# Normalized graph aggregation with residual and layer norm, then top-2 routed experts

A Trainium2 kernel in raw Bass, and a series of changes to it. Each change is traced through the code, then its result is given.

The kernel adds the adjacency matrix and its transpose, scales by node degree, and multiplies by the node rows with split high and low parts that accumulate in PSUM. Eleven row tiles are then given their residual, normalized, turned and routed: the tensor engine computes router logits and ranks, and the vector engine picks two experts for each token. A last loop of 29 slot tiles gathers token rows by indirect DMA, runs the two expert products with a Gelu between them, scales by the gate and scatters the result with an accumulating DMA. Each engine runs its own instruction stream over double buffers, with a few peeled steps before most loops. Between the streams, only counting semaphores order who writes and who reads each buffer and PSUM bank.

## The inputs

The reference program's inputs, by name, type and shape:

~~~text
x: float32 [1354, 512]
adj: float32 [1354, 1354]
L0_ffn_router_w: float32 [512, 8]
L0_ffn_router_b: float32 [8]
L0_ffn_W1: float32 [8, 512, 256]
L0_ffn_b1: float32 [8, 256]
L0_ffn_W2: float32 [8, 256, 512]
L0_ffn_b2: float32 [8, 512]
~~~

## The kernel

This version passes the check below. Parts that the changes do not touch are left out, as marked.

~~~python
from contextlib import ExitStack
import concourse.bass as bass
from concourse import mybir
F32 = mybir.dt.float32
F32R = mybir.dt.float32r
F16 = mybir.dt.float16
BF16 = mybir.dt.bfloat16
I32 = mybir.dt.int32
U32 = mybir.dt.uint32
ALU = mybir.AluOpType
ACT = mybir.ActivationFunctionType
AX_X = mybir.AxisListType.X
ds = bass.ds
P = 128
N = 1354
D = 512
E = 8
FE = 256
TOP = 2
EPS = 1e-5
TILES = -(-N // P)
NP = TILES * P
DC = D // P
FC = FE // P
LAST = N - (TILES - 1) * P
SLOT_TILES = (TOP * N + E * (P - 1)) // P
ROW = D + E
STREAM = 7
KEEP = TILES - STREAM
GROUPS = (7, TILES - 7)
SC = STREAM * P
KC = KEEP * P
CHUNK = 512
W2_CHUNK = E * DC * FE // CHUNK
CHUNKS = W2_CHUNK + E * FC * D // CHUNK
EARLY = 22
ZERO_STORES = 16 * (1 + -(-(N + P) // P))
OUT_ROWS = N + P
def build(nc, x_rows, adj_rows, adjt_rows, adjt_cols, weights, router_w, router_b, b1, b2, out):
    with ExitStack() as ctx:
        base = -(-nc.sbuf_base // 32) * 32
        def at(name, offset, shape, dt):
            return nc.alloc_sbuf_tensor_at(name, shape, dt, offset=base + offset)
        def sem(name):
            return ctx.enter_context(nc.semaphore(name))
        def sems(name, n=2):
            return [sem(f"{name}{i}") for i in range(n)]
        ARENA = 212800
        ctx.enter_context(nc.sbuf_tensor("arena", [P, ARENA // 4], F32))
# ... lines 50 to 66 left out
        ZB = 110592
# ... lines 68 to 71 left out
        AB = 155648
        RB = 4 * NP
        a_row = [at(f"a_row{u}", AB + RB * u, [P, NP], F32) for u in range(2)]
        at_row = [at(f"at_row{u}", AB + RB * (2 + u), [P, NP], F32) for u in range(2)]
        sum_row = [at(f"sum_row{u}", AB + RB * (4 + u), [P, NP], F32) for u in range(2)]
        col = [at(f"col{u}", AB + RB * u, [P, NP], F32) for u in range(2)]
        col_hi = [at(f"col_hi{u}", AB + RB * (2 + u), [P, NP], F32R) for u in range(2)]
        col_lo = [at(f"col_lo{u}", AB + RB * (4 + u), [P, NP], F32R) for u in range(2)]
        o = AB
        def slot_buffer(name, cols, dt):
            nonlocal o
            both = [at(f"{name}{u}", o + 4 * cols * u, [P, cols], dt) for u in range(2)]
            o += 8 * cols
            return both
# ... lines 86 to 91 left out
        ht_lo = slot_buffer("ht_lo", FE, F32R)
        y_sum = slot_buffer("y_sum", D, F32)
        y_out = slot_buffer("y_out", D, F32)
        def tail(name, shape, dt, advance=True):
            nonlocal o
            t = at(name, o, shape, dt)
            if advance:
                size = 2 if dt == F16 else 4
                for n in shape[1:]:
                    size *= n
                o += -(-size // 32) * 32
            assert o <= AB + 6 * RB
            return t
        slot_token = tail("slot_token", [P, TILES * TOP, SLOT_TILES], F16)
        start_sel = tail("start_sel", [P, TILES * TOP, E], F32, advance=False)
        over_j = tail("over_j", [1, SLOT_TILES, E], F32)
        size_before = tail("size_before", [P, E, E], F32)
        token_0 = tail("token_0", [P, SLOT_TILES], F32)
        empty = tail("empty", [P, SLOT_TILES], F32)
        from_row = tail("from_row", [P, SLOT_TILES], U32)
        to_row = tail("to_row", [P, SLOT_TILES], U32)
        expert_f = tail("expert_f", [1, SLOT_TILES], F32)
        expert_of = tail("expert_of", [1, SLOT_TILES], I32)
        slot_gate = tail("slot_gate", [P, SLOT_TILES], F32)
        tile_of = tail("tile_of", [P, TILES * TOP], F32)
        total_i = tail("total_i", [P, E], I32)
        size_i = tail("size_i", [P, E], I32)
        size = tail("size", [P, E], F32)
        first = tail("first", [P, E], F32)
        end = tail("end", [P, E], F32)
        o = AB + 6 * RB
        def small(name, shape, dt=F32):
            nonlocal o
            size = {F32: 4, F32R: 4, I32: 4, U32: 4, F16: 2, BF16: 2}[dt]
            for n in shape[1:]:
                size *= n
            t = at(name, o, shape, dt)
            o += -(-size // 32) * 32
            assert o <= ARENA
            return t
        chunk = [small(f"chunk{u}", [P, CHUNK]) for u in range(2)]
        x1 = [small(f"x1{u}", [P, D]) for u in range(2)]
        row = [small(f"row{u}", [P, D]) for u in range(2)]
        zeros = at("zeros", o, [P, D], F32)
        slot_in_tile = small("slot_in_tile", [P, TILES * TOP, P], F16)
        ident = small("ident", [P, P])
        before = small("before", [P, P], BF16)
        ones = small("ones", [P, P], BF16)
        iota_p = small("iota_p", [P, P], F16)
        rb = small("rb", [P, E])
        rw = small("rw", [P, DC, E])
        places_left = small("places_left", [P, E])
        iota_j = small("iota_j", [P, SLOT_TILES])
        earlier = small("earlier", [P, E, E])
        token_1 = small("token_1", [P, TILES])
        real = small("real", [P, TILES])
        dump = small("dump", [P, 1])
        half = small("half", [P, 2])
        half_dinv = small("half_dinv", [P, TILES])
        chosen = small("chosen", [P, TILES, TOP, E])
        count = small("count", [P, TILES, E], BF16)
        tile_rank = small("tile_rank", [P, TILES * TOP])
        logits_all = small("logits_all", [P, TILES, E])
        gates = small("gates", [P, TILES, E])
        G = GROUPS[0]
        probs = small("probs", [P, G, E])
        marks = small("marks", [P, G, E])
        ranks = small("ranks", [P, G * TOP, E])
        top = small("top", [P, TOP, G])
        first_of = small("first_of", [P, G])
        inv_sum = small("inv_sum", [P, G])
        rank = small("rank", [P, G * TOP])
        rank_i = small("rank_i", [P, G * TOP], I32)
        in_tile = small("in_tile", [P, G * TOP])
        stats = small("stats", [P, 6])
        mv = [small(f"mv{u}", [P, 2]) for u in range(2)]
        pow_in = [small(f"pow_in{u}", [P, 2]) for u in range(2)]
        pow_out = [small(f"pow_out{u}", [P, 2]) for u in range(2)]
        from_now = [small(f"from_now{u}", [P, 1], U32) for u in range(2)]
        to_now = [small(f"to_now{u}", [P, 1], U32) for u in range(2)]
        bank = [ctx.enter_context(nc.psum_tensor(f"bank{b}", [P, 512], F32)) for b in range(8)]
        z_bank = [bank[i] if i < STREAM else bank[(7, 0, 1, 2)[i - STREAM]] for i in range(TILES)]
        x1_bank = [bank[3], bank[4]]
        turn_bank = bank[5]
        logits = bank[6][:, 0:E]
        rank_ps = bank[7][:, 0:GROUPS[0] * E]
        total_ps = bank[6][:, 0:E]
        token_ps = bank[5][:, 0:SLOT_TILES]
        xt_bank, h_bank, ht_bank, y_bank = bank[0:2], bank[2:4], bank[4:6], bank[6:8]
        rows_dram = nc.dram_tensor("rows_dram", [NP, ROW], F32, kind="Internal").ap()
        odd_dram = nc.dram_tensor("odd_dram", [OUT_ROWS, D], F32, kind="Internal").ap()
        zeros_ready = sem("zeros_ready")
        consts = sem("consts")
        small_in = sem("small_in")
        adj_in = sems("adj_in")
        power_ready = sem("power_ready")
        scale_ready = sem("scale_ready")
        sum_ready = sem("sum_ready")
        half_ready = sem("half_ready")
        y_ready = sem("y_ready")
        stream_hi_ready = sem("stream_hi_ready")
        keep_hi_ready = sem("keep_hi_ready")
        y_hi_ready = sem("y_hi_ready")
        stream_lo_ready = sem("stream_lo_ready")
        keep_lo_ready = sem("keep_lo_ready")
        y_lo_ready = sem("y_lo_ready")
        stream_used = sem("stream_used")
        z_done = sem("z_done")
        z_hi_ready = sem("z_hi_ready")
# ... lines 201 to 234 left out
        to_set = sem("to_set")
        gathered = sems("gathered")
        xt_done = sem("xt_done")
        xt_hi_ready = sem("xt_hi_ready")
        xt_lo_ready = sem("xt_lo_ready")
        gate_ready = sem("gate_ready")
        h_done = sem("h_done")
        h_sum_ready = sem("h_sum_ready")
        h_ready = sem("h_ready")
        ht_done = sem("ht_done")
        ht_hi_ready = sem("ht_hi_ready")
        ht_lo_ready = sem("ht_lo_ready")
        y_done = sem("y_done")
        y_sum_ready = sem("y_sum_ready")
        y_out_ready = sem("y_out_ready")
        added = sems("added")
        summed = sem("summed")
        dve_step = sem("dve_step")
        dve_passed = sem("dve_passed")
        pool_passed = sem("pool_passed")
        pool_step = sem("pool_step")
        def over(eng, count, peeled, looped, step):
            def straight(n):
                step(n, n % 2, n // 2 + 1)
            for n in range(peeled):
                straight(n)
            with eng.Fori(0, looped // 2) as turn:
                for v in range(2):
                    n = peeled + v
                    step(turn * 2 + n, n % 2, turn + n // 2 + 1)
            for n in range(peeled + looped, count):
                straight(n)
        def over_tiles(eng, step):
            over(eng, TILES, 3, TILES - 3, step)
        def over_slots(eng, step):
            over(eng, SLOT_TILES + 3, 5, (SLOT_TILES - 5) // 2 * 2, step)
        def works(n, lag):
            return not isinstance(n, int) or 0 <= n - lag < SLOT_TILES
        def w1(part, e, c):
            return part[:, :, :].rearrange("p n c -> p (n c)")[:, ds(e * (DC * FE) + c * FE, FE)]
        def w2(part, e, c):
            return part[:, :, :].rearrange("p n c -> p (n c)")[
                :, ds(e * (FC * D) + (W2_CHUNK * CHUNK + c * D), D)]
        block = ctx.enter_context(nc.Block())
        @block.sync
        def _(sp):
            def load_rows(k, u, use):
                if not isinstance(k, int) or k >= 2:
                    sp.wait_ge(sum_ready, k - 1)
                sp.dma_start(x_rows_in[:, ds(k, 1), :].rearrange("p k c -> p (k c)"),
                             x_rows[ds(k * P, P), :]).then_inc(adj_in[u], 16)
                sp.dma_start(a_row[u][:, :], adj_rows[ds(k * P, P), :]).then_inc(adj_in[u], 16)
                sp.dma_start(at_row[u][:, :], adjt_rows[ds(k * P, P), :]).then_inc(adj_in[u], 16)
            over_tiles(sp, load_rows)
            def load_col(i, u):
                sp.dma_start(col[u][:, :], adjt_cols[ds(i * P, P), :]).then_inc(col_in[u], 16)
            def load_x(i, u):
                sp.dma_start(x1[u][:, :], x_rows[ds(i * P, P), :]).then_inc(x_in[u], 16)
            def load_chunk(c, u):
                if not isinstance(c, int) or c >= 2:
                    sp.wait_ge(chunk_lo_ready, c - 1)
                sp.dma_start(chunk[u][:, :], weights[ds(c * P, P), :]).then_inc(chunk_in[u], 16)
# ... lines 297 to 307 left out
            def store_gates(g):
                a, b = sum(GROUPS[:g]), sum(GROUPS[:g + 1])
                sp.wait_ge(gates_ready, g + 1)
                sp.dma_start(rows_dram[a * P:b * P, D:ROW].rearrange("(i p) e -> p i e", p=P),
                             gates[:, a:b, :]).then_inc(gates_stored, 16)
            def store_tile(i, u, rows=P):
                sp.wait_ge(x1_ready, i + 1)
                sp.dma_start(out[ds(i * P, rows), :], x1[u][0:rows, :]).then_inc(x1_stored[u], 16)
                sp.wait_ge(xn_ready, i + 1)
                sp.dma_start(rows_dram[ds(i * P, P), 0:D], row[u][:, :]).then_inc(row_stored[u], 16)
            def serve_tile(i, u, use):
                sp.wait_ge(col_lo_ready, i + 1)
                sp.wait_ge(col_lo2_ready, i + 1)
                load_col(i + 2, u)
                load_chunk(i * 2, 0)
                load_chunk(i * 2 + 1, 1)
                store_tile(i, u)
                sp.wait_ge(x1_stored[u], 16 * use)
                load_x(i + 2, u)
            over(sp, TILES - 2, 3, TILES - 5, serve_tile)
            for i in range(TILES - 2, TILES):
                load_chunk(2 * i, 0)
                load_chunk(2 * i + 1, 1)
                store_tile(i, i % 2, P if i < TILES - 1 else LAST)
                if i == TILES - 2:
                    store_gates(0)
            with sp.Fori(0, (CHUNKS - EARLY) // 2) as t:
                load_chunk(t * 2 + EARLY, 0)
                load_chunk(t * 2 + (EARLY + 1), 1)
# ... lines 337 to 341 left out
        def _(pool):
# ... lines 343 to 351 left out
            pool.iota(places_left[:, :], pattern=[[-1, E]], base=E, channel_multiplier=0,
                      allow_small_or_imprecise_dtypes=True).then_inc(pool_step, 1)
            pool.iota(iota_j[:, :], pattern=[[1, SLOT_TILES]], base=0, channel_multiplier=0,
                      allow_small_or_imprecise_dtypes=True).then_inc(pool_step, 1)
            pool.iota(token_1[:, :], pattern=[[P, TILES]], base=1, channel_multiplier=1,
# ... lines 357 to 360 left out
            OWN = 12
# ... lines 362 to 370 left out
            pool.affine_select(out=real[:, :], in_=real[:, :], compare_op=ALU.is_ge, fill=0.0,
                               base=N - 1, pattern=[[-P, TILES]], channel_multiplier=-1).then_inc(consts, 1)
            def rows(k, u, use):
                before_tile = k * 2 + OWN
                pool.wait_ge(power_ready, k + 1)
# ... lines 376 to 393 left out
            def split_col(i, u):
                pool.wait_ge(col_hi_ready, i + 1)
                pool.tensor_tensor(col_lo[u][:, NP // 2:], col[u][:, NP // 2:],
                                   col_hi[u][:, NP // 2:].bitcast(F32), ALU.subtract).then_inc(col_lo_ready, 1)
            def split_chunk(c, u):
                pool.wait_ge(chunk_hi_ready, c + 1)
                pool.tensor_tensor(w_lo[:, ds(c, 1), :].rearrange("p k c -> p (k c)"), chunk[u][:, :],
                                   w_hi[:, ds(c, 1), :].rearrange("p k c -> p (k c)").bitcast(F32),
                                   ALU.subtract).then_inc(chunk_lo_ready, 1)
            def power(i, u):
                pool.wait_ge(var_ready, i + 1)
                pool.tensor_tensor(pow_out[u][:, 0:1], pow_in[u][:, 0:1], half[:, 0:1],
                                   ALU.pow).then_inc(rstd_ready, 1)
# ... lines 407 to 409 left out
            split_col(1, 1)
            pool.wait_ge(z_done, KEEP)
            def serve_tile(i, u, use, more=True):
                power(i, u)
                if more:
                    split_col(i + 2, u)
                split_chunk(i * 2, 0)
                split_chunk(i * 2 + 1, 1)
            over(pool, TILES - 2, 3, TILES - 5, serve_tile)
            for i in range(TILES - 2, TILES):
                serve_tile(i, i % 2, None, False)
            pool.wait_ge(col_used, TILES)
            with pool.Fori(0, (CHUNKS - EARLY) // 2) as t:
                split_chunk(t * 2 + EARLY, 0)
                split_chunk(t * 2 + (EARLY + 1), 1)
            pool.wait_ge(zeros_stored, ZERO_STORES)
            pool.wait_ge(index_ready, 2)
            pool.wait_ge(gates_stored, 32)
            for u in range(2):
                pool.wait_ge(row_stored[u], 16 * ((TILES - u + 1) // 2))
                pool.wait_ge(x1_stored[u], 16 * ((TILES - u + 1) // 2))
            def slots(n, u, use):
                if works(n, 0):
                    if not isinstance(n, int) or n >= 2:
                        pool.wait_ge(xt_done, n - 1)
                        pool.wait_ge(gate_ready, n - 1)
                    pool.tensor_copy(from_now[u][:, :], from_row[:, ds(n, 1)]).then_inc(from_set, 1)
                    pool.wait_ge(from_set, n + 1)
                    pool.sem_inc(pool_passed, 1)
                    pool.indirect_dma_start(xg[u][:, :], None, rows_dram,
                                            bass.IndirectOffsetOnAxis(ap=from_now[u][:, :], axis=0)
                                            ).then_inc(gathered[u], 16)
                if works(n, 6):
                    if not isinstance(n, int) or n >= 8:
                        pool.wait_ge(added[u], 16 * (use - 4))
                    pool.tensor_copy(to_now[u][:, :], to_row[:, ds(n - 6, 1)]).then_inc(to_set, 1)
                    pool.wait_ge(y_out_ready, n - 5)
                    pool.wait_ge(to_set, n - 5)
                    pool.sem_inc(pool_passed, 1)
                    pool.indirect_dma_start(odd_dram if u else out,
                                            bass.IndirectOffsetOnAxis(ap=to_now[u][:, :], axis=0),
                                            y_out[u][:, :], None, compute_op=ALU.add).then_inc(added[u], 16)
            over(pool, SLOT_TILES + 6, 9, (SLOT_TILES - 9) // 2 * 2, slots)
            for u in range(2):
                pool.wait_ge(added[u], 16 * ((SLOT_TILES - u + 1) // 2))
            pool.dma_start(out[0:N, :], odd_dram[0:N, :], accum_op=ALU.add, max_dma_last_dim=16 * D).then_inc(summed, 16)
            pool.wait_ge(summed, 16)
        @block.scalar
        def _(act):
            def rows(k, u, use):
                act.wait_ge(sum_ready, k + 1)
                if not isinstance(k, int) or k >= 2:
                    act.wait_ge(stream_used, k - 1)
                act.activation(stream_hi[u][:, :], sum_row[u][:, 0:SC], ACT.Copy).then_inc(stream_hi_ready, 1)
                act.activation(keep_hi[:, ds(k, 1), :].rearrange("p k c -> p (k c)"), sum_row[u][:, SC:NP],
                               ACT.Copy).then_inc(keep_hi_ready, 1)
                act.wait_ge(y_ready, k + 1)
                act.activation(y_hi[:, ds(k, 1), :].rearrange("p k c -> p (k c)"), y_row[u][:, :],
                               ACT.Copy).then_inc(y_hi_ready, 1)
            over_tiles(act, rows)
            def split_col(i, u, use):
                act.wait_ge(col_in[u], 16 * use)
                if not isinstance(i, int) or i >= 2:
                    act.wait_ge(col_used, i - 1)
                act.activation(col_hi[u][:, :], col[u][:, :], ACT.Copy).then_inc(col_hi_ready, 1)
            def split_chunk(c, u, use):
                act.wait_ge(chunk_in[u], 16 * use)
                act.activation(w_hi[:, ds(c, 1), :].rearrange("p k c -> p (k c)"), chunk[u][:, :],
                               ACT.Copy).then_inc(chunk_hi_ready, 1)
            act.wait_ge(sum_ready, TILES)
            split_col(0, 0, 1)
# ... lines 481 to 483 left out
            for i in range(TILES):
                if i >= STREAM:
                    act.wait_ge(z_done, i + 1 - STREAM)
                act.activation(z_hi[:, i, :], z_bank[i][:, :], ACT.Copy,
                               scale=half_dinv[:, i:i + 1]).then_inc(z_hi_ready, 1)
            def serve_tile(i, u, use, more=True):
                if more:
                    split_col(i + 2, u, use + 1)
                act.wait_ge(turned, i + 1)
                act.activation(xn_t[:, :, :].rearrange("p c q -> p (c q)"), turn_bank[:, :],
                               ACT.Copy).then_inc(xn_t_ready, 1)
                split_chunk(i * 2, 0, i + 1)
                split_chunk(i * 2 + 1, 1, i + 1)
            def exponentials(g):
                act.wait_ge(shifted, g + 1)
                act.activation(probs[:, 0:GROUPS[g], :], probs[:, 0:GROUPS[g], :], ACT.Exp).then_inc(exp_ready, 1)
            over(act, TILES - 2, 3, TILES - 5, serve_tile)
            exponentials(0)
            for i in range(TILES - 2, TILES):
                serve_tile(i, i % 2, i // 2 + 1, False)
            exponentials(1)
            with act.Fori(0, (CHUNKS - EARLY) // 2) as t:
                split_chunk(t * 2 + EARLY, 0, t + (EARLY // 2 + 1))
                split_chunk(t * 2 + (EARLY + 1), 1, t + (EARLY // 2 + 1))
            def slots(n, u, use):
                v = 1 - u
                if works(n, 0):
                    act.wait_ge(xt_done, n + 1)
                    if not isinstance(n, int) or n >= 2:
                        act.wait_ge(h_done, n - 1)
                    act.activation(xt_hi[u][:, :], xt_bank[u][:, :], ACT.Copy).then_inc(xt_hi_ready, 1)
                if works(n, 1):
                    act.wait_ge(h_sum_ready, n)
                    if not isinstance(n, int) or n >= 3:
                        act.wait_ge(ht_done, n - 2)
                    act.activation(h_act[v][:, :], h_sum[v][:, :], ACT.Gelu).then_inc(h_ready, 1)
                if works(n, 2):
                    act.wait_ge(ht_done, n - 1)
                    if not isinstance(n, int) or n >= 4:
                        act.wait_ge(y_done, n - 3)
                    act.activation(ht_hi[u][:, :], ht_bank[u][:, 0:FE], ACT.Copy).then_inc(ht_hi_ready, 1)
                if works(n, 3):
                    act.wait_ge(y_sum_ready, n - 2)
                    if not isinstance(n, int) or n >= 5:
                        act.wait_ge(added[v], 16 * (use - 3 + u))
                    act.activation(y_out[v][:, :], y_sum[v][:, :], ACT.Copy,
                                   scale=slot_gate[:, ds(n - 3, 1)]).then_inc(y_out_ready, 1)
            over_slots(act, slots)
        @block.tensor
        def _(pe):
            def product(ps, hi, lo, rhs_hi, rhs_lo, start, stop):
                pe.matmul(ps, lo, rhs_hi, start=start, stop=False, skip_group_check=True)
                pe.matmul(ps, hi, rhs_lo, start=False, stop=False, skip_group_check=True)
                return pe.matmul(ps, hi, rhs_hi, start=False, stop=stop, skip_group_check=True)
            def y_at(part, k):
                return part[:, ds(k, 1), :].rearrange("p k c -> p (k c)")
            def rows(k, u, use):
                pe.wait_ge(y_lo_ready, k + 1)
                pe.wait_ge(stream_lo_ready, k + 1)
                for i in range(STREAM):
                    last = product(bank[i][:, :], stream_hi[u][:, i * P:(i + 1) * P],
                                   stream_lo[u][:, i * P:(i + 1) * P], y_at(y_hi, k), y_at(y_lo, k),
                                   isinstance(k, int) and k == 0, True)
                last.then_inc(stream_used, 1)
            over_tiles(pe, rows)
            pe.wait_ge(keep_lo_ready, TILES)
            for i in range(KEEP):
                if i:
                    pe.wait_ge(z_lo_ready, i)
# ... lines 553 to 556 left out
                last.then_inc(z_done, 1)
            def turn(i, u):
                pe.wait_ge(xn_ready, i + 1)
                if not isinstance(i, int) or i >= 1:
                    pe.wait_ge(xn_t_ready, i)
                for c in range(DC):
                    last = pe.transpose(turn_bank[:, c * P:(c + 1) * P], row[u][:, c * P:(c + 1) * P], ident[:, :])
                last.then_inc(turned, 1)
            def route(i):
                pe.wait_ge(xn_t_ready, i + 1)
                if not isinstance(i, int) or i >= 1:
                    pe.wait_ge(logits_ready, i)
                for c in range(DC):
                    last = pe.matmul(logits, xn_t[:, c, :], rw[:, c, :], start=c == 0, stop=c == DC - 1)
                last.then_inc(logits_done, 1)
            def rank_group(g):
                a, b = sum(GROUPS[:g]), sum(GROUPS[:g + 1])
                pe.wait_ge(count_ready, g + 1)
                if g:
                    pe.wait_ge(slots_ready, g)
                pe.matmul(rank_ps[:, 0:(b - a) * E], before[:, :],
                          count[:, a:b, :].rearrange("p i e -> p (i e)"), start=True, stop=False)
                for i in range(b - 1):
                    at = max(i + 1, a)
                    last = pe.matmul(rank_ps[:, (at - a) * E:(b - a) * E], ones[:, :],
                                     count[:, i:i + 1, :].broadcast_to([P, b - at, E]),
                                     start=False, stop=i == b - 2)
                last.then_inc(rank_done, 1)
            def columns(i, u, use):
                pe.wait_ge(col_lo_ready, i + 1)
                pe.wait_ge(col_lo2_ready, i + 1)
                if not isinstance(i, int) or i >= 2:
                    pe.wait_ge(x1_ready, i - 1)
                for k in range(TILES):
                    if isinstance(i, int) and i == 0:
                        pe.wait_ge(z_lo_ready, max(k + 1, 5))
                    last = product(x1_bank[u][:, :], col_hi[u][:, k * P:(k + 1) * P],
                                   col_lo[u][:, k * P:(k + 1) * P], z_hi[:, k, :], z_lo[:, k, :],
                                   k == 0, k == TILES - 1)
                    if k == TILES - 1:
                        last.then_inc(col_used, 1)
                    if not isinstance(i, int) or i >= 1:
                        if k == 4:
                            turn(i - 1, 1 - u)
                        if k == 7:
                            route(i - 1)
                        if k == 3 and isinstance(i, int) and i == TILES - 1:
                            rank_group(0)
            pe.wait_ge(small_in, 32)
            pe.wait_ge(consts, 5)
            over(pe, TILES, 3, TILES - 5, columns)
            turn(TILES - 1, 0)
            route(TILES - 1)
            rank_group(1)
            for i in range(TILES):
                last = pe.matmul(total_ps, ones[:, :], count[:, i, :], start=i == 0, stop=i == TILES - 1)
            last.then_inc(total_done, 1)
            pe.wait_ge(place_ready, 1)
            for m in range(TILES * TOP):
                last = pe.matmul(token_ps, slot_in_tile[:, m, :], slot_token[:, m, :],
                                 start=m == 0, stop=m == TILES * TOP - 1)
            last.then_inc(token_done, 1)
            def slots(n, u, use):
                v = 1 - u
                if works(n, 0):
                    pe.wait_ge(gathered[u], 16 * use)
                    if not isinstance(n, int) or n >= 2:
                        pe.wait_ge(xt_lo_ready, n - 1)
                    for c in range(DC):
                        last = pe.transpose(xt_bank[u][:, c * P:(c + 1) * P], xg[u][:, c * P:(c + 1) * P],
                                            ident[:, :])
                    last.then_inc(xt_done, 1)
                if works(n, 1):
                    e = pe.value_load(expert_of[0:1, ds(n - 1, 1)], min_val=0, max_val=E - 1)
                    pe.wait_ge(xt_lo_ready, n)
                    if not isinstance(n, int) or n >= 3:
                        pe.wait_ge(h_sum_ready, n - 2)
                    for c in range(DC):
                        last = product(h_bank[v][:, 0:FE], xt_hi[v][:, c * P:(c + 1) * P],
                                       xt_lo[v][:, c * P:(c + 1) * P], w1(w_hi, e, c), w1(w_lo, e, c),
                                       c == 0, c == DC - 1)
                    last.then_inc(h_done, 1)
                if works(n, 2):
                    pe.wait_ge(h_ready, n - 1)
                    if not isinstance(n, int) or n >= 4:
                        pe.wait_ge(ht_lo_ready, n - 3)
                    for c in range(FC):
                        last = pe.transpose(ht_bank[u][:, c * P:(c + 1) * P], h_act[u][:, c * P:(c + 1) * P],
                                            ident[:, :])
                    last.then_inc(ht_done, 1)
                if works(n, 3):
                    e = pe.value_load(expert_of[0:1, ds(n - 3, 1)], min_val=0, max_val=E - 1)
                    pe.wait_ge(ht_lo_ready, n - 2)
                    if not isinstance(n, int) or n >= 5:
                        pe.wait_ge(y_sum_ready, n - 4)
                    else:
                        pe.wait_ge(chunk_lo_ready, CHUNKS)
                    for c in range(FC):
                        last = product(y_bank[v][:, :], ht_hi[v][:, c * P:(c + 1) * P],
                                       ht_lo[v][:, c * P:(c + 1) * P], w2(w_hi, e, c), w2(w_lo, e, c),
                                       c == 0, c == FC - 1)
                    last.then_inc(y_done, 1)
# ... lines 659 to 661 left out
        def _(dve):
# ... lines 663 to 665 left out
                def then(self, ins, apart=False):
                    self.n += 1
                    ins.then_inc(dve_step, 1)
                    dve.wait_ge(dve_step, self.base + self.n)
                    if apart:
                        dve.sem_inc(dve_passed, 1)
            own = Steps()
            def counted(per_tile, step, count, peeled, looped):
                start = own.base + own.n
                def one(k, u, use):
                    own.base, own.n = k * per_tile + start, 0
                    step(k, u, use)
                    assert own.n == per_tile, own.n
                over(dve, count, peeled, looped, one)
                own.base, own.n = start + count * per_tile, 0
            def rows(k, u, use):
                dve.wait_ge(adj_in[u], 48 * use)
                if not isinstance(k, int) or k >= 2:
                    dve.wait_ge(stream_lo_ready, k - 1)
# ... lines 685 to 688 left out
                dve.scalar_tensor_tensor(sum_row[u][:, ds(k * P, P)], ident[:, :], 2.0,
                                         sum_row[u][:, ds(k * P, P)], ALU.mult, ALU.add).then_inc(sum_ready, 1)
                dve.tensor_scalar(deg[:, :], row_sum[:, :], 0.5, 1.0, ALU.mult, ALU.add).then_inc(dve_step, 1)
                own.n += 1
                own.then(dve.bn_stats(stats[:, :], x_at(k)), apart=True)
                dve.bn_aggr(mv[u][:, :], stats[:, :]).then_inc(dve_step, 1)
                own.n += 1
                dve.tensor_scalar(power_in[u][:, 0:1], deg[:, :], 1e-30, None, ALU.max).then_inc(dve_step, 1)
                own.n += 1
                own.then(dve.tensor_scalar(positive[u][:, :], deg[:, :], 0.0, None, ALU.is_gt))
                dve.tensor_scalar(power_in[u][:, 1:2], mv[u][:, 1:2], EPS, None, ALU.add).then_inc(power_ready, 1)
                if not isinstance(k, int) or k >= 1:
                    low_part(k - 1, 1 - u)
# ... lines 702 to 706 left out
            def x_at(k):
                return x_rows_in[:, ds(k, 1), :].rearrange("p k c -> p (k c)")
            def low_part(k, u):
                dve.wait_ge(stream_hi_ready, k + 1)
                dve.tensor_tensor(stream_lo[u][:, :], sum_row[u][:, 0:SC], stream_hi[u][:, :].bitcast(F32),
                                  ALU.subtract).then_inc(stream_lo_ready, 1)
# ... lines 713 to 715 left out
            def split_col(i, u):
                dve.wait_ge(col_hi_ready, i + 1)
                dve.tensor_tensor(col_lo[u][:, 0:NP // 2], col[u][:, 0:NP // 2],
                                  col_hi[u][:, 0:NP // 2].bitcast(F32), ALU.subtract).then_inc(col_lo2_ready, 1)
# ... lines 720 to 729 left out
            def take_logits(i):
                dve.wait_ge(logits_done, i + 1)
                dve.tensor_tensor(logits_all[:, ds(i, 1), :].rearrange("p i e -> p (i e)"), logits, rb[:, :],
                                  ALU.add).then_inc(logits_ready, 1)
            def norm_tile(i, u, use, more=True):
                dve.wait_ge(x_in[u], 16 * use)
                dve.wait_ge(col_used, i + 1)
                dve.tensor_tensor(x1[u][:, :], x1_bank[u][:, :], x1[u][:, :], ALU.add).then_inc(x1_ready, 1)
                dve.wait_ge(x1_ready, i + 1)
                own.then(dve.bn_stats(stats[:, :], x1[u][:, :]), apart=True)
                own.then(dve.bn_aggr(mv[u][:, :], stats[:, :]))
                dve.tensor_scalar(pow_in[u][:, 0:1], mv[u][:, 1:2], EPS, None, ALU.add).then_inc(var_ready, 1)
                if not isinstance(i, int) or i >= 1:
                    take_logits(i - 1)
                if not isinstance(i, int) or i >= 2:
                    dve.wait_ge(row_stored[u], 16 * (use - 1))
                dve.wait_ge(rstd_ready, i + 1)
                dve.tensor_scalar(row[u][:, :], x1[u][:, :], mv[u][:, 0:1], pow_out[u][:, 0:1],
# ... lines 748 to 750 left out
            def route_group(g):
# ... lines 752 to 755 left out
                def wide(x):
                    return x[:, :, None].broadcast_to([P, n, E])
# ... lines 758 to 778 left out
                own.then(dve.tensor_tensor(pr, chosen[:, a:b, 1, :], wide(top[:, 1, 0:n]), ALU.mult))
                dve.tensor_tensor(gates[:, a:b, :], mk, pr, ALU.add).then_inc(gates_ready, 1)
                if b == TILES:
                    own.then(dve.tensor_tensor(
# ... lines 783 to 785 left out
                dve.tensor_tensor(count[:, a:b, :], chosen[:, a:b, 0, :], chosen[:, a:b, 1, :],
                                  ALU.add).then_inc(count_ready, 1)
            def place_group(g):
                a, b = sum(GROUPS[:g]), sum(GROUPS[:g + 1])
# ... lines 790 to 837 left out
            own.then(dve.tensor_reduce(expert_f[:, :], over_j[:, :, :], AX_X, ALU.add))
            dve.tensor_scalar(expert_of[:, :], expert_f[:, :], float(E - 1), None, ALU.min).then_inc(index_ready, 1)
            dve.wait_ge(token_done, 1)
            own.then(dve.tensor_scalar(token_0[:, :], token_ps, -1.0, None, ALU.add))
            own.then(dve.tensor_scalar(empty[:, :], token_ps, 0.0, None, ALU.is_equal))
            own.then(dve.tensor_scalar(from_row[:, :], token_0[:, :], 0.0, None, ALU.max))
            dve.scalar_tensor_tensor(to_row[:, :], empty[:, :], dump[:, :], token_0[:, :],
                                     ALU.mult, ALU.add).then_inc(index_ready, 1)
            dve.wait_ge(index_ready, 2)
            dve.wait_ge(bias_in, 32)
            def slots(n, u, use):
                v = 1 - u
                if works(n, 0):
                    dve.wait_ge(xt_hi_ready, n + 1)
                    dve.tensor_tensor(xt_lo[u][:, :], xt_bank[u][:, :], xt_hi[u][:, :].bitcast(F32),
                                      ALU.subtract).then_inc(xt_lo_ready, 1)
                    e = dve.value_load(expert_of[0:1, ds(n, 1)], min_val=0, max_val=E - 1)
                    dve.tensor_copy(slot_gate[:, ds(n, 1)], xg[u][:, ds(e + D, 1)]).then_inc(gate_ready, 1)
                if works(n, 1):
                    e = dve.value_load(expert_of[0:1, ds(n - 1, 1)], min_val=0, max_val=E - 1)
                    dve.wait_ge(h_done, n)
                    if not isinstance(n, int) or n >= 3:
                        dve.wait_ge(h_ready, n - 2)
                    dve.tensor_tensor(h_sum[v][:, :], h_bank[v][:, 0:FE], b1_all[:, ds(e * FE, FE)],
                                      ALU.add).then_inc(h_sum_ready, 1)
                if works(n, 2):
                    dve.wait_ge(ht_hi_ready, n - 1)
                    dve.tensor_tensor(ht_lo[u][:, :], ht_bank[u][:, 0:FE], ht_hi[u][:, :].bitcast(F32),
                                      ALU.subtract).then_inc(ht_lo_ready, 1)
                if works(n, 3):
                    e = dve.value_load(expert_of[0:1, ds(n - 3, 1)], min_val=0, max_val=E - 1)
                    dve.wait_ge(y_done, n - 2)
                    if not isinstance(n, int) or n >= 5:
                        dve.wait_ge(y_out_ready, n - 4)
                    dve.tensor_tensor(y_sum[v][:, :], y_bank[v][:, :], b2_all[:, ds(e * D, D)],
                                      ALU.add).then_inc(y_sum_ready, 1)
            over_slots(dve, slots)
_TENSORS = ["x_rows", "adj_rows", "adjt_rows", "adjt_cols", "weights", "router_w", "router_b", "b1", "b2"]
def kernel(x, adj, L0_ffn_router_w, L0_ffn_router_b, L0_ffn_W1, L0_ffn_b1, L0_ffn_W2, L0_ffn_b2):
# ... lines 877 to 896 left out
    args = [nc.dram_tensor(f"{n}_dram", arrays[n].shape, F32, kind="ExternalInput").ap() for n in _TENSORS]
    out = nc.dram_tensor("out_dram", [OUT_ROWS, D], F32, kind="ExternalOutput").ap()
# ... lines 899 to 902 left out
~~~

## The check

Each version is built for the chip and then run in the instruction-level simulator with its race detector on. The run must end, and the outputs must be finite and agree with the reference within bounds. A version can fail by a data race (a PSUM bank conflict among them), a semaphore race, a deadlock, NaN or inf, wrong values, a read of memory that it has not written, or a refusal by the build. The simulator fills memory that was never written with NaN and refuses most reads of bytes that still belong to an earlier tile.

## Change 1, to the kernel above

~~~diff
--- before.py
+++ after.py
@@ -174,9 +174,9 @@
         x1_bank = [bank[3], bank[4]]
         turn_bank = bank[5]
         logits = bank[6][:, 0:E]
-        rank_ps = bank[7][:, 0:GROUPS[0] * E]
-        total_ps = bank[6][:, 0:E]
-        token_ps = bank[5][:, 0:SLOT_TILES]
+        rank_ps = bank[6][:, 64:64 + GROUPS[0] * E]
+        total_ps = bank[6][:, 128:128 + E]
+        token_ps = bank[6][:, 192:192 + SLOT_TILES]
         xt_bank, h_bank, ht_bank, y_bank = bank[0:2], bank[2:4], bank[4:6], bank[6:8]
         rows_dram = nc.dram_tensor("rows_dram", [NP, ROW], F32, kind="Internal").ap()
         odd_dram = nc.dram_tensor("odd_dram", [OUT_ROWS, D], F32, kind="Internal").ap()
~~~

The change places `rank_ps`, `total_ps` and `token_ps` in separate columns of `bank[6]`, which already holds `logits`. Two things are to be checked: whether every matmul with `start=True` into `bank[6]` comes when no other accumulation there is unfinished, and whether the tensor engine writes `bank[6]` only when the vector engine is not reading `rank_ps` or another region of it.

Besides the `rows` products before them and `y_bank[0]` after them, the accumulations that land in `bank[6]` are the four matmuls of `route`, the seven of `rank_group(0)`, and those of `rank_group(1)`, `total_ps` and `token_ps`. Each runs from its `start=True` to its stop with no other matmul into that bank between them, and a start clears written-bits, not data. The first place holds.

The vector engine reads tile 8's `logits` in `take_logits(8)`, called from `norm_tile(9)` once `col_used` is 10, so after `columns(9)` has ended. It waits for `logits_done` at 9, raised by `route(8)`. By then the tensor engine can be in `columns(10)`, and at `k == 3` it issues `rank_group(0)` into columns 64 to 119 of the same bank. That waits only for `count_ready` at 1, the counts of tiles 0 to 6, which need none of tile 8's logits. The last `logits_ready` it waited for is 8, which covers tile 7.

So the rank matmuls can write `bank[6]` during that read, on all partitions. The Trainium skill's PSUM page makes this a collision even in disjoint columns. `route(9)`, at `k == 7`, waits for no read of `rank_ps` either, but is issued later.

Verdict: it fails with a data race.

Result: the version failed with a data race.

~~~text
PsumBankConflict: PSUM bank conflict (core 0): DVE READ(bank6) and the earlier PE WRITE(bank6) both use PSUM bank 6, partitions 0-31, and nothing orders them: the earlier instruction is PE instruction #784 and engine DVE is only synchronized with PE instructions through #765. Two engines may not access one 2048-byte PSUM bank within the same 32-partition quadrant at the same time, reads included and whether or not their bytes overlap (here partitions 0-127 on PE and 0-127 on DVE): the bank is one single-ported RAM per partition and the hardware does not arbitrate. On trn2 the NEFF runs to completion and NRT reports TRAINIUM_NC_ERROR_TYPE_PSUM_COLLISION (NRT_EXEC_COMPLETED_WITH_ERR, code 1004), a colliding read can return corrupted data and a colliding Activation or DVE write is mostly dropped; measured for every pairing of a PE write, an Activation read or write and a DVE read or write in one block, clean across quadrants and across banks. Order the two with a semaphore wait, or put them on different banks. (neuron-cc's scheduler fences such pairs, in a pass concourse does not run; Tile serializes the accesses to each PSUM bank.)
[cut]
~~~

## Change 2, to the kernel above

~~~diff
--- before.py
+++ after.py
@@ -131,6 +131,7 @@
             return t
         chunk = [small(f"chunk{u}", [P, CHUNK]) for u in range(2)]
         x1 = [small(f"x1{u}", [P, D]) for u in range(2)]
+        y_out += [at(f"y_out{u + 2}", AB + 6 * RB + 4 * D * (2 + u), [P, D], F32) for u in range(2)]
         row = [small(f"row{u}", [P, D]) for u in range(2)]
         zeros = at("zeros", o, [P, D], F32)
         slot_in_tile = small("slot_in_tile", [P, TILES * TOP, P], F16)
@@ -253,15 +254,15 @@
         dve_passed = sem("dve_passed")
         pool_passed = sem("pool_passed")
         pool_step = sem("pool_step")
-        def over(eng, count, peeled, looped, step):
+        def over(eng, count, peeled, looped, step, turns_of=2):
             def straight(n):
-                step(n, n % 2, n // 2 + 1)
+                step(n, n % turns_of, n // 2 + 1)
             for n in range(peeled):
                 straight(n)
-            with eng.Fori(0, looped // 2) as turn:
-                for v in range(2):
+            with eng.Fori(0, looped // turns_of) as turn:
+                for v in range(turns_of):
                     n = peeled + v
-                    step(turn * 2 + n, n % 2, turn + n // 2 + 1)
+                    step(turn * turns_of + n, n % turns_of, turn * (turns_of // 2) + n // 2 + 1)
             for n in range(peeled + looped, count):
                 straight(n)
         def over_tiles(eng, step):
@@ -428,7 +429,8 @@
             for u in range(2):
                 pool.wait_ge(row_stored[u], 16 * ((TILES - u + 1) // 2))
                 pool.wait_ge(x1_stored[u], 16 * ((TILES - u + 1) // 2))
-            def slots(n, u, use):
+            def slots(n, q, use):
+                u = q % 2
                 if works(n, 0):
                     if not isinstance(n, int) or n >= 2:
                         pool.wait_ge(xt_done, n - 1)
@@ -505,8 +507,8 @@
             with act.Fori(0, (CHUNKS - EARLY) // 2) as t:
                 split_chunk(t * 2 + EARLY, 0, t + (EARLY // 2 + 1))
                 split_chunk(t * 2 + (EARLY + 1), 1, t + (EARLY // 2 + 1))
-            def slots(n, u, use):
-                v = 1 - u
+            def slots(n, q, use):
+                u, v = q % 2, 1 - q % 2
                 if works(n, 0):
                     act.wait_ge(xt_done, n + 1)
                     if not isinstance(n, int) or n >= 2:
@@ -524,11 +526,11 @@
                     act.activation(ht_hi[u][:, :], ht_bank[u][:, 0:FE], ACT.Copy).then_inc(ht_hi_ready, 1)
                 if works(n, 3):
                     act.wait_ge(y_sum_ready, n - 2)
-                    if not isinstance(n, int) or n >= 5:
-                        act.wait_ge(added[v], 16 * (use - 3 + u))
-                    act.activation(y_out[v][:, :], y_sum[v][:, :], ACT.Copy,
+                    if not isinstance(n, int) or n >= 7:
+                        act.wait_ge(added[v], 16 * (use - 4 + u))
+                    act.activation(y_out[(q - 3) % 4][:, :], y_sum[v][:, :], ACT.Copy,
                                    scale=slot_gate[:, ds(n - 3, 1)]).then_inc(y_out_ready, 1)
-            over_slots(act, slots)
+            over(act, SLOT_TILES + 3, 7, (SLOT_TILES - 7) // 4 * 4, slots, 4)
         @block.tensor
         def _(pe):
             def product(ps, hi, lo, rhs_hi, rhs_lo, start, stop):
~~~

The change adds two `y_out` buffers at the addresses of `x1`, and has the scalar engine's `slots` rotate over four, in a loop unrolled by four. Two things are to be checked: whether the stores of `x1` have finished before `y_out[2]` and `y_out[3]` are written, and whether the pool's scatter for each slot reads the `y_out` buffer that the activation for that slot wrote.

`y_out[2]` and `y_out[3]` start two and three times 2048 bytes past `AB + 6 * RB`, behind the two `chunk` buffers, so they lie on `x1[0]` and `x1[1]`. The pool waits for `x1_stored` at 96 and 80, all eleven stores, before its first gather. The scalar engine's first slot needs `xt_done`, which needs that gather. The first place holds.

The scalar engine puts slot s into `y_out[(q - 3) % 4]`, which is s mod 4. The pool's `over` call passes no `turns_of`, so its `q` is n mod 2 and its scatter reads `y_out[u]`. Slot 2, written to `y_out[2]`, is scattered at the pool's n = 8 from `y_out[0]`.

At n = 7 the scalar engine writes slot 4 into `y_out[0]`. With `use` 4 and `u` 1 it waits for `added[0]` at 16, slot 0's scatter alone. Slot 2's scatter, which takes `added[0]` to 32, reads the same buffer with nothing ordering the two. It would also add stale rows, but values are compared only after the run, and the race stands inside it.

Verdict: it fails with a data race.

Result: the version failed with a data race.

~~~text
RaceCondition: Single-core race (core 0)
WRITE(y_out0_106) without proper synchronization with prior op READ(y_out0_106) that updates added0 to 32, but this WRITE only waited on added0 >= 16. The prior op is SDMA packets on SWDGE queue 0 (qPoolDynamic) engines 0,1,2,3,4,5,6,7,8,9,10,11,12,13,14,15 (#11 on engine 0).
Prior Instruction I-872 :  PL DMACopy out=[dt.float32@out_dram_set:[[512, 1482], [1, 512]]] in=[dt.float32@y_out0_106_set:[[512, 128], [1, 512]], dt.uint32@to_now0_172_set:[[1, 128], [1, 1]], R[Pool_last_index_870]] queue=qPoolDynamic mode=Copy oob_is_err=True cce_op=AluOpType.add single_packet=False ant_dge_precooked=False  update:S[added0]+=16
[cut]
~~~

## Change 3, to the kernel above

~~~diff
--- before.py
+++ after.py
@@ -131,6 +131,7 @@
             return t
         chunk = [small(f"chunk{u}", [P, CHUNK]) for u in range(2)]
         x1 = [small(f"x1{u}", [P, D]) for u in range(2)]
+        y_out += [at(f"y_out{u + 2}", AB + 6 * RB + 4 * D * (2 + u), [P, D], F32) for u in range(2)]
         row = [small(f"row{u}", [P, D]) for u in range(2)]
         zeros = at("zeros", o, [P, D], F32)
         slot_in_tile = small("slot_in_tile", [P, TILES * TOP, P], F16)
@@ -253,15 +254,15 @@
         dve_passed = sem("dve_passed")
         pool_passed = sem("pool_passed")
         pool_step = sem("pool_step")
-        def over(eng, count, peeled, looped, step):
+        def over(eng, count, peeled, looped, step, turns_of=2):
             def straight(n):
-                step(n, n % 2, n // 2 + 1)
+                step(n, n % turns_of, n // 2 + 1)
             for n in range(peeled):
                 straight(n)
-            with eng.Fori(0, looped // 2) as turn:
-                for v in range(2):
+            with eng.Fori(0, looped // turns_of) as turn:
+                for v in range(turns_of):
                     n = peeled + v
-                    step(turn * 2 + n, n % 2, turn + n // 2 + 1)
+                    step(turn * turns_of + n, n % turns_of, turn * (turns_of // 2) + n // 2 + 1)
             for n in range(peeled + looped, count):
                 straight(n)
         def over_tiles(eng, step):
@@ -428,7 +429,8 @@
             for u in range(2):
                 pool.wait_ge(row_stored[u], 16 * ((TILES - u + 1) // 2))
                 pool.wait_ge(x1_stored[u], 16 * ((TILES - u + 1) // 2))
-            def slots(n, u, use):
+            def slots(n, q, use):
+                u = q % 2
                 if works(n, 0):
                     if not isinstance(n, int) or n >= 2:
                         pool.wait_ge(xt_done, n - 1)
@@ -448,8 +450,8 @@
                     pool.sem_inc(pool_passed, 1)
                     pool.indirect_dma_start(odd_dram if u else out,
                                             bass.IndirectOffsetOnAxis(ap=to_now[u][:, :], axis=0),
-                                            y_out[u][:, :], None, compute_op=ALU.add).then_inc(added[u], 16)
-            over(pool, SLOT_TILES + 6, 9, (SLOT_TILES - 9) // 2 * 2, slots)
+                                            y_out[(q - 6) % 4][:, :], None, compute_op=ALU.add).then_inc(added[u], 16)
+            over(pool, SLOT_TILES + 6, 9, (SLOT_TILES - 9) // 4 * 4, slots, 4)
             for u in range(2):
                 pool.wait_ge(added[u], 16 * ((SLOT_TILES - u + 1) // 2))
             pool.dma_start(out[0:N, :], odd_dram[0:N, :], accum_op=ALU.add, max_dma_last_dim=16 * D).then_inc(summed, 16)
@@ -505,8 +507,8 @@
             with act.Fori(0, (CHUNKS - EARLY) // 2) as t:
                 split_chunk(t * 2 + EARLY, 0, t + (EARLY // 2 + 1))
                 split_chunk(t * 2 + (EARLY + 1), 1, t + (EARLY // 2 + 1))
-            def slots(n, u, use):
-                v = 1 - u
+            def slots(n, q, use):
+                u, v = q % 2, 1 - q % 2
                 if works(n, 0):
                     act.wait_ge(xt_done, n + 1)
                     if not isinstance(n, int) or n >= 2:
@@ -524,11 +526,11 @@
                     act.activation(ht_hi[u][:, :], ht_bank[u][:, 0:FE], ACT.Copy).then_inc(ht_hi_ready, 1)
                 if works(n, 3):
                     act.wait_ge(y_sum_ready, n - 2)
-                    if not isinstance(n, int) or n >= 5:
-                        act.wait_ge(added[v], 16 * (use - 3 + u))
-                    act.activation(y_out[v][:, :], y_sum[v][:, :], ACT.Copy,
+                    if not isinstance(n, int) or n >= 7:
+                        act.wait_ge(added[v], 16 * (use - 4 + u))
+                    act.activation(y_out[(q - 3) % 4][:, :], y_sum[v][:, :], ACT.Copy,
                                    scale=slot_gate[:, ds(n - 3, 1)]).then_inc(y_out_ready, 1)
-            over_slots(act, slots)
+            over(act, SLOT_TILES + 3, 7, (SLOT_TILES - 7) // 4 * 4, slots, 4)
         @block.tensor
         def _(pe):
             def product(ps, hi, lo, rhs_hi, rhs_lo, start, stop):
~~~

The change adds two `y_out` buffers at the addresses of `x1`, and has both the scalar engine's and the pool's `slots` rotate over all four. Two things are to be checked: whether `(q - 3) % 4` and `(q - 6) % 4` name the same buffer for each slot, and whether the waits on `added` and `x1_stored` cover the last reader of each buffer before it is rewritten.

The scalar engine writes slot s = n - 3 and the pool scatters slot s = n - 6. Both calls pass `turns_of` as 4: one peels 7 steps, the other 9, each loops 20, and `q` is n mod 4 in peeled and looped steps. `(q - 3) % 4` and `(q - 6) % 4` are then both s mod 4, the same buffer.

Slots 0 to 3 fill each buffer for the first time. From n = 7 the wait is `16 * (use - 4 + u)` on `added[v]`. At n = 7 that is 16 on `added[0]`, slot 0's scatter; at n = 8, 16 on `added[1]`, slot 1's; at n = 9, 32 on `added[0]`, slot 2's. Each time it counts slot s - 4, the buffer's last reader. `pool.wait_ge(added[u], 16 * (use - 4))` keeps one scatter in flight per semaphore, so no later one fills the count.

`y_out[2]` and `y_out[3]` lie on `x1`. Before its first gather the pool waits for `x1_stored` at 96 and 80, all eleven stores, and for `row_stored` at the same counts, whose stores follow the vector engine's last read of `x1`; the scalar engine's `xt_done` depends on that gather.

Verdict: it passes the check.

Result: the version passed the check.
